# A change to a kernel

A Trainium2 kernel in raw Bass. Each change is traced through the code before it is run; then its result is given, and at the end why.

## The inputs

From the reference program:

~~~python
kernel_name = 'mk_gnn_resnorm_d4_gnn_r8_53d14e'
~~~

The reference program's inputs, by name, type and shape:

~~~text
x: float32 [12500, 64]
src: int32 [200000]
dst: int32 [200000]
edge_attr_32: float32 [200000, 32]
edge_type_32: int32 [200000]
L0_gnn_W1_l: float32 [64, 64]
L0_gnn_b1: float32 [64]
L0_gnn_W1_r: float32 [64, 64]
L0_gnn_W2_l: float32 [64, 64]
L0_gnn_b2: float32 [64]
L0_gnn_W2_r: float32 [64, 64]
L2_gnn_relation_emb: float32 [32, 64]
L2_gnn_W: float32 [128, 64]
L3_gnn_W1: float32 [96, 64]
L3_gnn_b1: float32 [64]
L3_gnn_W2: float32 [64, 64]
L3_gnn_b2: float32 [64]
~~~

## The kernel

This version passes the check below. Parts that the changes do not touch are left out, as marked.

~~~python
from contextlib import ExitStack
import concourse.bass as bass
from concourse import mybir
ALU = mybir.AluOpType
ACT = mybir.ActivationFunctionType
# ... lines 6 to 11 stand in the diff
D = 64
EA = 32
REL = 32
NB = 100
ROWS = P * NB
PAD_NODE = 98 * P
G = 7
J = 1568
JG = J // G
T = (P * J + 99 * (P - 1)) // P
TG = T // G
BIG = 1.0e30
# ... lines 24 to 26 left out
class Chain:
    def __init__(self, eng, sem):
        self.eng, self.sem, self.n, self.loop = eng, sem, 0, 0
    def inc(self, ins):
        ins.then_inc(self.sem, 1)
        self.n += 1
    def wait(self):
        self.eng.wait_ge(self.sem, self.loop + self.n)
    def link(self, ins):
        self.inc(ins)
        self.wait()
    def enter(self, i, steps):
        self.loop, self.steps, self.at = i * steps, steps, self.n
    def leave(self, trips):
        assert self.n - self.at == self.steps, (self.n - self.at, self.steps)
        self.loop = 0
        self.n = self.at + self.steps * trips
def build(nc, A, out, debug=None):
    with ExitStack() as ctx:
        def sb(name, shape, dt=F32):
            return ctx.enter_context(nc.sbuf_tensor(name, shape, dt))
        def sem(name):
            return ctx.enter_context(nc.semaphore(name))
# ... lines 50 to 62 stand in the diff
        small = sb("small", [P, 8])
        cnt = sb("cnt", [P, NB])
        base = sb("base", [P, NB])
# ... lines 66 to 75 stand in the diff
        rec_d = dram("rec_d", [P * T, 2 + EA])
        rec_s = dram("rec_s", [P * T, 3])
        table = [dram(f"table{i}", [ROWS, 96 if i >= 2 else D]) for i in range(4)]
        s_const = sem("s_const")
        s_dma = sem("s_dma")
        dma_n = [0]
        s_v = sem("s_v")
        vn = [0]
        s_nop = sem("s_nop")
        s_scat = [sem(f"s_scat{h}") for h in range(2)]
        s_st = [sem(f"s_st{h}") for h in range(2)]
        s_ea = [sem(f"s_ea{h}") for h in range(2)]
        s_rd = [sem(f"s_rd{h}") for h in range(2)]
        s_cp = [sem(f"s_cp{h}") for h in range(2)]
        s_ac = [sem(f"s_ac{h}") for h in range(2)]
        s_pe = sem("s_pe")
# ... lines 92 to 96 left out
        with nc.Block() as block:
            @block.gpsimd
            def _(pool):
# ... lines 100 to 119 left out
        def rank(o):
# ... lines 121 to 123 left out
            blkF, mask, scan, pos = view(1, 0), view(1, 1), view(1, 2), view(1, 3)
# ... lines 125 to 246 left out
                def load(i, h, first):
                    if not first:
                        sp.wait_ge(s_st[h], st0 + i)
                    sp.dma_start(M[h][:, 0:G * EA], ea_v[:, bass.ds((2 * i + h) * (G * EA), G * EA)]
                                 ).then_inc(s_ea[h], 16)
# ... lines 252 to 287 left out
        def readback(o):
# ... lines 289 to 293 left out
            rv = rec.rearrange("(p t) w -> p (t w)", p=P)
            def sync(sp):
                def load(i, h, first):
                    if not first:
                        sp.wait_ge(s_cp[h], c0 + i * PW)
                    sp.dma_start(buf[h], rv[:, bass.ds((2 * i + h) * (CT * W), CT * W)]).then_inc(s_rd[h], 16)
# ... lines 300 to 304 left out
            def vector(dve):
                with dve.Fori(0, trips, 1) as i:
                    for h in range(2):
# ... lines 308 to 312 left out
                        nc.vector.tensor_copy(loc[o][:, col], bF[:, :, 1]).then_inc(s_cp[h], 1)
                        if o == "s":
                            nc.vector.tensor_copy(rel[:, col], bF[:, :, 2]).then_inc(s_cp[h], 1)
            n_sort["rd"] += 16 * trips
            n_sort["cp"] += PW * trips
# ... lines 318 to 326 stand in the diff
        nv = [sb(f"nv{i}", [P, NB]) for i in range(3)]
        dinv = sb("dinv", [P, NB])
        s_lc, s_lt, s_la, s_lm, s_lo = (sem(n) for n in ("s_lc", "s_lt", "s_la", "s_lm", "s_lo"))
        lin_n = [0]
        def node_linear(inA, scale, inB, w, bias_ap, relu, dst):
            K = P if inB is not None else D
            base_n = lin_n[0]
            R = NB // 4
            with nc.Block() as block:
                @block.vector
                def _(dve):
# ... lines 338 to 352 left out
                    def finish(i):
# ... lines 354 to 356 left out
                        if bias_ap is not None:
                            ins = nc.vector.tensor_tensor(dst[:, b4, :], src, bias_ap.unsqueeze(1).to_broadcast([P, 4, D]), ALU.add)
                        else:
                            ins = nc.vector.tensor_copy(dst[:, b4, :], src)
# ... lines 361 to 369 left out
                def _(pe):
                    def blocks(i, first):
# ... lines 372 to 374 left out
                        for k in range(4):
                            last = nc.tensor.transpose(ps[0][:, k * P:(k + 1) * P], ct[:, k, :], ident[:])
# ... lines 377 to 380 left out
                        for k in range(4):
                            last = nc.tensor.matmul(ps[2][:, k * D:(k + 1) * D], ctT[0:K, k * P:(k + 1) * P], w,
# ... lines 383 to 388 left out
                def _(act):
                    def copy(i, first):
                        act.wait_ge(s_lt, base_n + i + 1)
                        if not first:
                            act.wait_ge(s_lm, base_n + i)
                        nc.scalar.copy(ctT[0:K, :], ps[0][0:K, :]).then_inc(s_la, 1)
                    copy(0, True)
                    with act.Fori(1, R, 1) as i:
                        copy(i, False)
# ... lines 398 to 401 left out
                def _(dve):
                    c = Chain(dve, s_v)
                    c.n = vn[0]
                    f(c)
                    vn[0] = c.n
# ... lines 407 to 413 left out
                def _(act):
                    nc.scalar.activation(r[:], v[:], ACT.Sqrt).then_inc(s_sq, 1)
# ... lines 416 to 455 left out
                def _(sp):
                    tv = tab.rearrange("(p b) w -> p b w", p=P)
                    for src, lo, hi in parts:
                        sp.dma_start(tv[:, :, lo:hi], src).then_inc(s_dma, 16)
                    sp.wait_ge(s_dma, dma_n[0] + 16 * len(parts))
# ... lines 461 to 463 left out
        s_oh, s_grp, s_acc, s_add = sem("s_oh"), sem("s_grp"), sem("s_acc"), sem("s_add")
        n_ix, n_pass, n_g, n_acc = [0], [0], [0], [0]
        R = TG // 2
        iota_b = iota_n[:, :].unsqueeze(1).to_broadcast([P, G, P])
        def tile_blocks(engine, o, g):
            return nc.values_load_multi_w_load_instructions(
                tblk[o][:, bass.ds(g * 8, G)], engines=[engine], min_val=0, max_val=NB - 1,
                skip_runtime_bounds_check_because="a tile's block is a count of buckets minus one")[1]
# ... lines 472 to 561 left out
            def _(sp):
                rank_sync(sp)
                scat_sync(sp)
            @block.gpsimd
            def _(pool):
                rank_pool(pool)
                scat_pool(pool)
# ... lines 569 to 571 left out
        _, scat_scalar, scat_pool = scatter("s")
# ... lines 573 to 582 left out
        with nc.Block() as block:
            @block.sync
            def _(sp):
# ... lines 586 to 610 left out
        if debug != "l0":
# ... lines 612 to 617 left out
            for layer in range(3):
# ... lines 619 to 628 left out
                l2norm(H, Z, H)
                vector_steps(l1_next)
            def l1_end(c):
# ... lines 632 to 638 stand in the diff
        run = [sb(f"run{h}", [P, G + 1]) for h in range(2)]
# ... lines 640 to 646 stand in the diff
        s_ix4 = [sem(f"s_iy{h}") for h in range(SL)]
        def need(eng, s, v):
# ... lines 649 to 672 stand in the diff
                def _(pool):
                    def step(t, u, turn):
                        pool_wait(pool, s_ix4[u], ix0[u] + turn + 1)
# ... lines 676 to 680 left out
                    for u in range(SL):
                        pool.wait_ge(s_ga[u], 16 * G * len(range(u, TG, SL)))
                @block.scalar
                def _(act):
                    def stage(g, u):
                        need(act, q["w"], b0 + g - SL + 1 if not isinstance(g, int) or g >= SL else 0)
                        nc.scalar.copy(nidx[u][:], far["s"][:, bass.ds(g * G, G)]).then_inc(s_ix4[u], 1)
                    def step(t, u, turn):
                        v = (u + 3) % SL
# ... lines 690 to 702 stand in the diff
                            act.wait_ge(q["arg"], b0 + t)
                            if there(t - 3):
                                act.wait_ge(s_grp, n_g[0] + t - 2)
                            Wv = M2[v % 2][:, 0:G * 65].rearrange("p (g w) -> p g w", w=65)
                            nc.scalar.activation(Wv[:, :, D], sc[v % 2][:], ACT.Exp).then_inc(q["ex"], 1)
                            act.wait_ge(q["ex"], b0 + t)
                            for k in range(G):
                                ins = nc.scalar.activation(Wv[:, k, 0:D], M4[v][:, k * 96:k * 96 + D], ACT.Copy,
                                                           scale=Wv[:, k, D:D + 1])
# ... lines 712 to 744 stand in the diff
                        if there(t + 1):
                            turn_onehots(t + 1, w)
# ... lines 747 to 754 stand in the diff
                        if there(t):
                            pe.wait_ge(q["v"], b0 + t + 1)
                            for k in range(G):
                                last = nc.tensor.transpose(ps[2 + k // 4][:, (k % 4) * P:(k % 4 + 1) * P],
                                                           V[u % 2][:, k * P:(k + 1) * P], ident[:])
# ... lines 760 to 765 stand in the diff
                                last = nc.tensor.matmul(ps[6 + v % 2][:, k * 65:(k + 1) * 65],
                                                        S4[v][:, k * P:(k + 1) * P],
                                                        M2[v % 2][:, k * 65:(k + 1) * 65], start=True, stop=True)
                            last.then_inc(s_grp, 1)
# ... lines 770 to 773 left out
                def _(dve):
                    c = Chain(dve, q["own"])
# ... lines 776 to 785 stand in the diff
                        tv = ty[:].rearrange("p (g r) -> p g r", r=REL)
                        uv = V2[:].rearrange("p (g r) -> p g r", r=REL)
# ... lines 788 to 791 left out
                        dve.wait_ge(s_ga[u], 16 * G * (turn + 1))
                        dve.wait_ge(q["p"], b0 + g + 1)
# ... lines 794 to 798 left out
                        if there(g - 2):
                            dve.wait_ge(q["ex"], b0 + g - 1)
# ... lines 801 to 803 left out
                        dve.wait_ge(q["mask"], b0 + g + 1)
                        Vv = V[u % 2].rearrange("p (g n) -> p g n", n=P)
                        nc.vector.tensor_tensor(Vv, Vv, s1[:].unsqueeze(2).to_broadcast([P, G, P]),
                                                ALU.add).then_inc(q["v"], 1)
                    def maxima(g, u):
                        new, old = run[u % 2], run[1 - u % 2]
                        dve.wait_ge(q["vt"], b0 + g + 1)
                        c.inc(nc.vector.tensor_copy(new[:, 0:1], old[:, G:G + 1]))
                        c.inc(nc.vector.tensor_reduce(mt[:, 0:4], ps[2][:, 0:512].rearrange("p (g n) -> p g n", n=P),
                                                      AX, ALU.max))
                        c.link(nc.vector.tensor_reduce(mt[:, 4:G], ps[3][:, 0:3 * P].rearrange("p (g n) -> p g n", n=P),
# ... lines 815 to 825 stand in the diff
                        if there(g + 2):
                            dve.wait_ge(q["p"], b0 + g + 3)
                        c.link(nc.vector.tensor_tensor(s1[:], s1[:], ps[4 + u % 2][:, 256:256 + G],
# ... lines 829 to 842 stand in the diff
                            onehot4(t + 1, (u + 1) % SL)
                        if there(t - 1):
                            maxima(t - 1, (u + 3) % SL)
                        if there(t):
                            scores(t, u, turn)
                        if there(t - 1):
# ... lines 849 to 861 stand in the diff
                nc.tensor.matmul(ps[0][0:D, 0:REL], wts["WT"][:, 0:D], wts["relT"][:], start=True, stop=True)
                nc.tensor.matmul(ps[0][0:D, REL:2 * REL], wts["WT"][:, D:2 * D], wts["relT"][:], start=True,
                                 stop=True).then_inc(s_pe, 1)
            @block.vector
            def _(dve):
                dve.wait_ge(s_pe, pen[0] + 1)
                nc.vector.tensor_copy(pq_w[:], ps[0][0:D, 0:2 * REL]).then_inc(s_v, 1)
                dve.wait_ge(s_v, vn[0] + 1)
# ... lines 870 to 875 stand in the diff
            c.link(nc.vector.tensor_copy(row.rearrange("p (g w) -> p g w", w=G),
                                         tblk["s"].rearrange("p (g w) -> p g w", w=8)[:, :, 0:G]))
# ... lines 878 to 880 left out
        with nc.Block() as block:
            CH = 476
            @block.tensor
            def _(pe):
                for n, k in enumerate(range(0, T, CH)):
                    w = min(CH, T - k)
                    nc.tensor.matmul(ps[n][:, 0:w], ones[0:1, :], nodes[4][0:1, T + k:T + k + w], start=True,
                                     stop=True).then_inc(s_pe, 1)
            @block.vector
            def _(dve):
                for n, k in enumerate(range(0, T, CH)):
                    w = min(CH, T - k)
                    dve.wait_ge(s_pe, pen[0] + n + 1)
                    nc.vector.tensor_scalar(fresh[:, k:k + w], ps[n][:, 0:w], -BIG, None, ALU.mult)
        pen[0] += 4
        for hop in range(2):
            node_linear(Y, None, None, pq_w[:], None, False, Z)
# ... lines 898 to 907 stand in the diff
                c.link(nc.vector.tensor_tensor(Z, acc[:, :, 0:D], bc(nv[0]), ALU.mult))
                c.link(nc.vector.tensor_tensor(Y, Y, Z, ALU.add))
# ... lines 910 to 913 left out
        with nc.Block() as block:
            @block.sync
            def _(sp):
                sp.dma_start(X, table[2].rearrange("(p b) w -> p b w", p=P)[:, :, 0:D]).then_inc(s_dma, 16)
                sp.wait_ge(s_dma, dma_n[0] + 16)
        dma_n[0] += 16
# ... lines 920 to 1041 stand in the diff
        vector_steps(l3_end)
        layernorm(Y, H, X)
        with nc.Block() as block:
            @block.sync
            def _(sp):
                sp.dma_start(out[0:97 * P, :].rearrange("(b p) w -> p b w", p=P), X[:, 0:97, :]).then_inc(s_dma, 16)
                sp.dma_start(out[97 * P:NODES, :], X[0:NODES - 97 * P, 97, :]).then_inc(s_dma, 16)
                sp.wait_ge(s_dma, dma_n[0] + 32)
# ... lines 1050 to 1083 left out
~~~

## The check

Each version is built for the chip and then run in the instruction-level simulator with its race detector on. The run must end, and the outputs must be finite and agree with the reference within bounds. A version can fail by a data race, a semaphore race, a deadlock, NaN or inf, wrong values, a read of memory that it has not written, or a refusal by the build. The simulator fills memory that was never written with NaN and refuses most reads of bytes that still belong to an earlier tile.

## Change 1, to the kernel above

~~~diff
--- before.py
+++ after.py
@@ -6,6 +6,7 @@
 AX = mybir.AxisListType.X
 F32 = mybir.dt.float32
 I32 = mybir.dt.int32
+BF16 = mybir.dt.bfloat16
 P = 128
 NODES = 12500
 EDGES = 200000
@@ -50,13 +51,16 @@
         def dram(name, shape, dt=F32):
             return nc.dram_tensor(name, shape, dt, kind="Internal").ap()
         NA = NB * D
-        nodes = [sb(f"nodes{i}", [P, NB * (D + 1) if i == 3 else NA]) for i in range(5)]
+        nodes12 = sb("nodes12", [P, 2 * NA])
+        nodes = [sb("nodes0", [P, NA]), nodes12[:, 0:NA], nodes12[:, NA:2 * NA], sb("nodes3", [P, NB * (D + 1)]),
+                 sb("nodes4", [P, NA])]
         far = {o: sb(f"far_{o}", [P, T], I32) for o in "ds"}
         loc = {o: sb(f"loc_{o}", [P, T]) for o in "ds"}
         rel = sb("rel", [P, T])
         tblk_sb = sb("tblk", [33, TG * 8], I32)
         tblk = {"d": tblk_sb[0:1, :], "s": tblk_sb[32:33, :]}
         ident = sb("ident", [P, P])
+        ident16 = sb("ident16", [P, P], BF16)
         before = sb("before", [P, P])
         ones = sb("ones", [P, P])
         iota_n = sb("iota_n", [P, P])
@@ -66,10 +70,11 @@
         S = [sb(f"S{h}", [P, G * P]) for h in range(2)]
         ST = [sb(f"ST{h}", [P, G * P]) for h in range(2)]
         M = [sb(f"M{h}", [P, G * 96]) for h in range(2)]
-        spare = [nodes[0][:, k * (G * P):(k + 1) * (G * P)] for k in range(7)]
-        S4 = [S[0][:], S[1][:], spare[0], spare[1]]
-        ST4 = [ST[0][:], ST[1][:], spare[2], spare[3]]
-        M4 = [M[0][:], M[1][:], spare[4][:, 0:G * 96], spare[5][:, 0:G * 96]]
+        GP = G * P
+        ST16 = [ST[k // 2][:].bitcast(BF16)[:, (k % 2) * GP:(k % 2 + 1) * GP] for k in range(4)]
+        def slots(array):
+            s16 = [array[:, 2 * GP:4 * GP].bitcast(BF16)[:, k * GP:(k + 1) * GP] for k in range(4)]
+            return [S[0][:], S[1][:], array[:, 0:GP], array[:, GP:2 * GP]], s16, array[:, 4 * GP:NA]
         M2 = [sb(f"M2{h}", [P, G * 65]) for h in range(2)]
         nidx = [sb(f"nidx{h}", [P, G], I32) for h in range(4)]
         ps = [ctx.enter_context(nc.psum_tensor(f"ps{i}", [P, 512], F32)) for i in range(8)]
@@ -318,9 +323,11 @@
             return sync, vector
         acc = nodes[3][:, 0:NB * (D + 1)].rearrange("p (b w) -> p b w", w=D + 1)
         X, H, Y, Z = (nodes[i][:, 0:NA].rearrange("p (b w) -> p b w", w=D) for i in (0, 1, 2, 4))
-        ct = sb("ct", [P, 4, P])
-        ctT = sb("ctT", [P, 512])
-        wts = {n: sb(f"w_{n}", list(A[n].shape)) for n in ("w0a", "w0b", "w3a", "w3b", "w3c", "WT", "relT")}
+        work = sb("work", [P, 2 * 8 * (D + 1)])
+        ct_words, ctT_words = work[:, 0:8 * (D + 1)], work[:, 8 * (D + 1):]
+        ct = ct_words[:, 0:4 * P].rearrange("p (b w) -> p b w", w=P)
+        ctT = ctT_words[:, 0:4 * P]
+        wts = {n: sb(f"w_{n}", list(A[n].shape)) for n in ("w0a", "w0b", "w3a", "w3c", "WT", "relT")}
         bias = {n: sb(f"b_{n}", [P, D]) for n in ("b0a", "b0b", "b3a")}
         pq_w = sb("pq_w", [D, 2 * REL])
         rcnt = cnt
@@ -632,7 +639,10 @@
                 c.link(nc.vector.scalar_tensor_tensor(out=Y, in0=Y, scalar=0.25, in1=X, op0=ALU.mult, op1=ALU.add))
             vector_steps(l1_end)
             layernorm(Y, H, X)
-        V = [sb("V0", [P, G * P])[:], spare[6]]
+        V0 = sb("V0", [P, GP])
+        run3 = [sb(f"run3_{h}", [P, 3, G], BF16) for h in range(2)]
+        rest = sb("rest", [P, G])
+        sums = [w.rearrange("p (g w) -> p g w", w=D + 1) for w in (ct_words, ctT_words)]
         ty = sb("ty", [P, G * REL])
         sc = [sb(f"sc{h}", [P, G]) for h in range(2)]
         mt = sb("mt", [P, G])
@@ -640,7 +650,7 @@
         fac = [sb(f"fac{h}", [P, G]) for h in range(2)]
         fresh = far["d"][:].bitcast(F32)
         s_at = {n: sem("s_at_" + n) for n in ("st", "stc", "p", "mask", "v", "vt", "max", "me", "arg", "ex", "w", "agg",
-                                              "fac", "own", "acc")}
+                                              "fac", "own", "acc", "s32", "out")}
         n_at = [0, 0]
         SL = 4
         ga4 = [[sem(f"s_gb{n}_{h}") for h in range(SL)] for n in range(2)]
@@ -649,24 +659,29 @@
             if not isinstance(v, int) or v > 0:
                 eng.wait_ge(s, v)
         def schedule(eng, step, extra, enter=None, leave=None):
-            for t in range(2):
+            PEEL = SL + 2
+            for t in range(PEEL):
                 step(t, t % SL, t // SL)
-            LOOPS = (TG - 2) // SL - 1
+            LOOPS = (TG - PEEL) // SL - 1
             with eng.Fori(0, LOOPS, 1) as i:
                 if enter:
                     enter(i)
                 for u in range(SL):
-                    step(i * SL + (2 + u), (2 + u) % SL, i + (2 + u) // SL)
+                    step(i * SL + (PEEL + u), (PEEL + u) % SL, i + (PEEL + u) // SL)
             if leave:
                 leave(LOOPS)
-            for t in range(2 + SL * LOOPS, TG + extra):
+            for t in range(PEEL + SL * LOOPS, TG + extra):
                 step(t, t % SL, t // SL)
         def there(t, lo=0, hi=TG):
             return not isinstance(t, int) or lo <= t < hi
-        def attention_pass(hop, tab, Pn):
+        def attention_pass(hop, tab, P3):
+            S4, S16, more = slots(nodes[0])
+            V = [V0[:], more[:, 0:GP]]
+            M4 = [M[0][:], M[1][:], more[:, GP:GP + G * 96], more[:, GP + G * 96:GP + 2 * G * 96]]
             s_ga = ga4[hop]
             q = s_at
             b0, own0 = n_at
+            turned = ps[0][:].bitcast(BF16)[:, 0:GP]
             ix0 = [hop * len(range(u, TG, SL)) for u in range(SL)]
             with nc.Block() as block:
                 @block.gpsimd
@@ -690,13 +705,15 @@
                         w = (u + 1) % SL
                         if there(t + 1):
                             act.wait_ge(q["st"], b0 + t + 2)
-                            nc.scalar.copy(ST4[w][:, 0:512], ps[0][:, 0:512]).then_inc(q["stc"], 1)
-                            nc.scalar.copy(ST4[w][:, 512:G * P], ps[1][:, 0:G * P - 512]).then_inc(q["stc"], 1)
+                            nc.scalar.copy(ST16[w], turned).then_inc(q["stc"], 1)
                             act.wait_ge(s_oh, n_g[0] + t + 2)
                             if there(t - 1):
                                 act.wait_ge(q["vt"], b0 + t)
-                            nc.scalar.activation(V[w % 2], S4[w], ACT.Copy, bias=-BIG,
+                            nc.scalar.activation(V[w % 2], S16[w], ACT.Copy, bias=-BIG,
                                                  scale=BIG).then_inc(q["mask"], 1)
+                            if there(t - 3):
+                                act.wait_ge(s_grp, n_g[0] + t - 2)
+                            nc.scalar.copy(S4[w], S16[w]).then_inc(q["s32"], 1)
                         if there(t - 1):
                             act.wait_ge(q["max"], b0 + t)
                             nc.scalar.activation(fac[v % 2][:], fac[v % 2][:], ACT.Exp).then_inc(q["fac"], 1)
@@ -712,33 +729,45 @@
                             ins.then_inc(q["w"], 1)
                             if there(t + 3):
                                 stage(t + 3, v)
+                        if there(t - 2):
+                            x = (u + 2) % SL
+                            g = t - 2
+                            blk = tile_blocks(mybir.EngineType.Activation, "s", g)
+                            act.wait_ge(q["acc"], b0 + t - 1)
+                            for k in range(G):
+                                ins = nc.scalar.copy(acc[:, bass.ds(blk[k], 1), :],
+                                                     sums[x % 2][:, k + 1:k + 2, :])
+                            ins.then_inc(q["out"], 1)
                     def stage_first(act):
                         act.wait_ge(q["st"], b0 + 1)
-                        nc.scalar.copy(ST4[0][:, 0:512], ps[0][:, 0:512]).then_inc(q["stc"], 1)
-                        nc.scalar.copy(ST4[0][:, 512:G * P], ps[1][:, 0:G * P - 512]).then_inc(q["stc"], 1)
+                        nc.scalar.copy(ST16[0], turned).then_inc(q["stc"], 1)
                         act.wait_ge(s_oh, n_g[0] + 1)
-                        nc.scalar.activation(V[0], S4[0], ACT.Copy, bias=-BIG, scale=BIG).then_inc(q["mask"], 1)
+                        nc.scalar.activation(V[0], S16[0], ACT.Copy, bias=-BIG, scale=BIG).then_inc(q["mask"], 1)
+                        nc.scalar.copy(S4[0], S16[0]).then_inc(q["s32"], 1)
                     for g in range(SL):
                         stage(g, g)
                     stage_first(act)
-                    schedule(act, step, 1)
+                    schedule(act, step, 2)
                 @block.tensor
                 def _(pe):
                     def turn_onehots(g, u):
                         pe.wait_ge(s_oh, n_g[0] + g + 1)
-                        need(pe, q["stc"], 2 * (b0 + g))
+                        need(pe, q["stc"], b0 + g)
                         for k in range(G):
-                            last = nc.tensor.transpose(ps[k // 4][:, (k % 4) * P:(k % 4 + 1) * P],
-                                                       S4[u][:, k * P:(k + 1) * P], ident[:])
+                            last = nc.tensor.transpose(turned[:, k * P:(k + 1) * P],
+                                                       S16[u][:, k * P:(k + 1) * P], ident16[:])
                         last.then_inc(q["st"], 1)
                     def near_part(g, u):
                         blk = tile_blocks(mybir.EngineType.PE, "s", g)
-                        pe.wait_ge(q["stc"], 2 * (b0 + g + 1))
+                        pe.wait_ge(q["stc"], b0 + g + 1)
                         if there(g - 2):
                             pe.wait_ge(q["v"], b0 + g - 1)
                         for k in range(G):
-                            last = nc.tensor.matmul(ps[4 + u % 2][:, k * REL:(k + 1) * REL], ST4[u][:, k * P:(k + 1) * P],
-                                                    Pn[:, bass.ds(blk[k], 1), 0:REL], start=True, stop=True)
+                            for j in range(3):
+                                last = nc.tensor.matmul(ps[4 + u % 2][:, k * REL:(k + 1) * REL],
+                                                        ST16[u][:, k * P:(k + 1) * P],
+                                                        P3[:, bass.ds(blk[k], 1), j * REL:(j + 1) * REL],
+                                                        start=(j == 0), stop=(j == 2))
                         last.then_inc(q["p"], 1)
                     def step(t, u, turn):
                         v, w = (u + 3) % SL, (u + 1) % SL
@@ -747,8 +776,10 @@
                         if there(t - 1):
                             pe.wait_ge(q["max"], b0 + t)
                             for k in range(G):
-                                last = nc.tensor.matmul(ps[4 + v % 2][:, 256 + k:257 + k], ST4[v][:, k * P:(k + 1) * P],
-                                                        run[v % 2][:, k + 1:k + 2], start=True, stop=True)
+                                for j in range(3):
+                                    last = nc.tensor.matmul(ps[4 + v % 2][:, 256 + k:257 + k],
+                                                            ST16[v][:, k * P:(k + 1) * P],
+                                                            run3[v % 2][:, j, k:k + 1], start=(j == 0), stop=(j == 2))
                             last.then_inc(q["me"], 1)
                         if there(t + 1):
                             near_part(t + 1, w)
@@ -760,6 +791,7 @@
                             last.then_inc(q["vt"], 1)
                         if there(t - 1):
                             pe.wait_ge(q["w"], b0 + t)
+                            pe.wait_ge(q["s32"], b0 + t)
                             if there(t - 3):
                                 pe.wait_ge(q["acc"], b0 + t - 2)
                             for k in range(G):
@@ -776,10 +808,10 @@
                     c.n = own0
                     def onehot4(g, u):
                         if there(g - SL):
-                            dve.wait_ge(s_grp, n_g[0] + g - SL + 1)
-                            dve.wait_ge(q["mask"], b0 + g - SL + 1)
+                            dve.wait_ge(q["s32"], b0 + g - SL + 1)
+                            dve.wait_ge(q["st"], b0 + g - SL + 1)
                         near = loc["s"][:, bass.ds(g * G, G)].unsqueeze(2).to_broadcast([P, G, P])
-                        nc.vector.tensor_tensor(S4[u].rearrange("p (g n) -> p g n", g=G), iota_b, near,
+                        nc.vector.tensor_tensor(S16[u].rearrange("p (g n) -> p g n", g=G), iota_b, near,
                                                 ALU.is_equal).then_inc(s_oh, 1)
                     def scores(g, u, turn):
                         Mv = M4[u].rearrange("p (g w) -> p g w", w=96)
@@ -815,11 +847,13 @@
                                                        AX, ALU.max))
                         fr = fresh[:, bass.ds(g * G, G)]
                         c.link(nc.vector.tensor_tensor_scan(new[:, 1:G + 1], fr, mt[:], new[:, 0:1], ALU.add, ALU.max))
-                        if there(g - 2):
-                            dve.wait_ge(q["acc"], b0 + g - 1)
-                        c.link(nc.vector.tensor_tensor(fac[u % 2][:], new[:, 0:G], fr, ALU.add))
-                        nc.vector.tensor_tensor(fac[u % 2][:], fac[u % 2][:], new[:, 1:G + 1],
-                                                ALU.subtract).then_inc(q["max"], 1)
+                        r3 = run3[u % 2]
+                        c.inc(nc.vector.tensor_tensor(fac[u % 2][:], new[:, 0:G], fr, ALU.add))
+                        c.link(nc.vector.tensor_copy(r3[:, 0, :], new[:, 1:G + 1]))
+                        c.inc(nc.vector.tensor_tensor(fac[u % 2][:], fac[u % 2][:], new[:, 1:G + 1], ALU.subtract))
+                        c.link(nc.vector.tensor_tensor(rest[:], new[:, 1:G + 1], r3[:, 0, :], ALU.subtract))
+                        c.link(nc.vector.tensor_copy(r3[:, 1, :], rest[:]))
+                        nc.vector.tensor_tensor(r3[:, 2, :], rest[:], r3[:, 1, :], ALU.subtract).then_inc(q["max"], 1)
                     def exponents(g, u):
                         s1 = sc[u % 2]
                         dve.wait_ge(q["me"], b0 + g + 1)
@@ -829,14 +863,16 @@
                                                        ALU.subtract))
                         nc.vector.tensor_scalar(s1[:], s1[:], 0.0, None, ALU.min).then_inc(q["arg"], 1)
                     def accumulate(g, u):
-                        blk = tile_blocks(mybir.EngineType.DVE, "s", g)
+                        R0, R1 = sums[1 - u % 2], sums[u % 2]
+                        if there(g - 2):
+                            dve.wait_ge(q["out"], b0 + g - 1)
+                        c.link(nc.vector.tensor_copy(R1[:, 0, :], R0[:, G, :]))
                         dve.wait_ge(q["fac"], b0 + g + 1)
                         dve.wait_ge(s_grp, n_g[0] + g + 1)
                         for k in range(G):
-                            a = acc[:, bass.ds(blk[k], 1), :]
                             c.link(nc.vector.scalar_tensor_tensor(
-                                out=a, in0=a, scalar=fac[u % 2][:, k:k + 1],
-                                in1=ps[6 + u % 2][:, k * 65:(k + 1) * 65].unsqueeze(1), op0=ALU.mult, op1=ALU.add))
+                                out=R1[:, k + 1, :], in0=R1[:, k, :], scalar=fac[u % 2][:, k:k + 1],
+                                in1=ps[6 + u % 2][:, k * 65:(k + 1) * 65], op0=ALU.mult, op1=ALU.add))
                         dve.sem_inc(q["acc"], 1)
                     def step(t, u, turn):
                         if there(t + 1):
@@ -849,13 +885,19 @@
                             exponents(t - 1, (u + 3) % SL)
                         if there(t - 2):
                             accumulate(t - 2, (u + 2) % SL)
-                    steps = SL * (1 + 4 + 3 + 2 + 1 + G)
+                    steps = SL * (5 + 9 + 1 + 1 + G)
                     onehot4(0, 0)
                     schedule(dve, step, 2, lambda i: c.enter(i, steps), lambda n: c.leave(n))
                     n_at[1] = c.n
             n_g[0] += TG
             n_at[0] += TG
         V2 = sb("V2", [P, G * REL])
+        acc3 = nodes[3][:, 0:NB * 3 * REL // 2].bitcast(BF16).rearrange("p (b w) -> p b w", w=3 * REL)
+        def split3(c, a, parts):
+            c.link(nc.vector.tensor_copy(parts[0], a))
+            c.link(nc.vector.tensor_tensor(a, a, parts[0], ALU.subtract))
+            c.link(nc.vector.tensor_copy(parts[1], a))
+            c.link(nc.vector.tensor_tensor(parts[2], a, parts[1], ALU.subtract))
         with nc.Block() as block:
             @block.tensor
             def _(pe):
@@ -870,6 +912,7 @@
         pen[0] += 1
         vn[0] += 1
         def l2_start(c):
+            c.inc(nc.vector.tensor_copy(ident16[:], ident[:]))
             c.inc(nc.vector.tensor_copy(Y, X))
             c.inc(nc.vector.tensor_copy(H, X))
             row = nodes[4][0:1, 0:T]
@@ -898,10 +941,15 @@
             t2 = table[2 + hop]
             store_table(t2, [(Y, 0, D), (Z[:, :, REL:2 * REL], D, D + REL)])
             def hop_start(c):
+                near, near3 = Z[:, :, 0:REL], acc3[:, :, :]
+                split3(c, near, [near3[:, :, j * REL:(j + 1) * REL] for j in range(3)])
+                words = NB * 3 * REL // 2
+                c.link(nc.vector.tensor_copy(nodes[4][:, 0:words], nodes[3][:, 0:words]))
                 clear_acc(c)
+                c.inc(nc.vector.memset(sums[1], 0.0))
                 c.link(nc.vector.memset(run[1][:], -BIG))
             vector_steps(hop_start)
-            attention_pass(hop, t2, Z)
+            attention_pass(hop, t2, nodes[4][:, 0:NB * 3 * REL // 2].bitcast(BF16).rearrange("p (b w) -> p b w", w=3 * REL))
             def hop_sum(c):
                 c.link(nc.vector.tensor_scalar(nv[0][:, :], acc[:, :, D], 1e-30, None, ALU.max))
                 c.link(nc.vector.reciprocal(nv[0][:], nv[0][:]))
@@ -920,122 +968,198 @@
         vector_steps(lambda c: c.link(nc.vector.tensor_tensor(Y, X, H, ALU.add)))
         layernorm(Y, H, X)
         EW = G * (2 + EA)
-        eb = [M[0][:, h * EW:(h + 1) * EW] for h in range(2)]
-        eT, hT, uc = V[0], ST[1][0:D + 1, :], M[1][:, 0:G * D]
-        q3 = {n: sem("s_m_" + n) for n in ("eb", "eb1", "st", "stc", "uc", "h", "hc", "m", "mc")}
-        s_eb = [q3["eb"], q3["eb1"]]
-        def edge_mlp_pass(U):
+        KE = 3 * EA
+        hT = [V0[0:D + 1, :], work[0:D + 1, 0:GP]]
+        w_ea = sb("w_ea", [KE, D])
+        w_ea3 = [sb(f"w_ea3_{j}", [KE, D], BF16) for j in range(3)]
+        q3 = {n: sem("s_m_" + n) for n in ("eb0", "eb1", "eb2", "eb3", "own", "split", "st", "et", "s32", "uc", "h", "hc",
+                                           "m", "mc", "run", "out")}
+        s_eb = [q3[f"eb{k}"] for k in range(4)]
+        def edge_mlp_pass(U3):
             q = q3
+            S4, S16, more = slots(nodes[4])
+            eb = [more[:, k * EW:(k + 1) * EW] for k in range(4)]
+            at = 4 * EW
+            HE = G * KE // 2
+            e16 = [more[:, at + k * HE:at + (k + 1) * HE].bitcast(BF16).rearrange("p (g w) -> p g w", w=KE)
+                   for k in range(2)]
+            at += 2 * HE
+            eT = [more[0:KE, at + k * (GP // 2):at + (k + 1) * (GP // 2)].bitcast(BF16) for k in range(2)]
+            assert at + GP <= NA - 4 * GP
+            UW = 3 * D // 2
+            uc = [M[k][:, 0:G * UW] for k in range(2)]
+            uc16 = [w.bitcast(BF16).rearrange("p (g w) -> p g w", w=3 * D) for w in uc]
+            U3w = U3.rearrange("p (b w) -> p b w", w=UW)
+            turned = ps[0][:].bitcast(BF16)[:, 0:GP]
+            e_turned = ps[1][0:KE, :].bitcast(BF16)[:, 0:GP]
             rv = rec_d.rearrange("(p t) w -> p (t w)", p=P)
-            WR = 2 + EA
+            g0 = n_g[0]
             with nc.Block() as block:
                 @block.sync
                 def _(sp):
-                    def load(i, h, first):
-                        g = 2 * i + h
-                        if not first:
-                            sp.wait_ge(q["st"], g - 1)
-                        sp.dma_start(eb[h], rv[:, bass.ds(g * (G * WR), G * WR)]).then_inc(s_eb[h], 16)
-                    for h in range(2):
-                        load(0, h, True)
-                    with sp.Fori(1, R, 1) as i:
-                        for h in range(2):
-                            load(i, h, False)
+                    def step(t, u, turn):
+                        if there(t - SL):
+                            sp.wait_ge(q["split"], t - SL + 1)
+                        sp.dma_start(eb[u], rv[:, bass.ds(t * EW, EW)]).then_inc(s_eb[u], 16)
+                    for t in range(4):
+                        step(t, t, 0)
+                    with sp.Fori(1, TG // SL, 1) as i:
+                        for u in range(SL):
+                            step(i * SL + u, u, i)
+                    for t in range(TG // SL * SL, TG):
+                        step(t, t % SL, t // SL)
                 @block.vector
                 def _(dve):
-                    onehot(dve, "d", 0, 0, True)
-                    onehot(dve, "d", 0, 1, True)
-                    add_tiles(dve, "d", 0, 0, ps[7])
-                    with dve.Fori(1, R, 1) as i:
-                        onehot(dve, "d", i, 0, False)
-                        add_tiles(dve, "d", i - 1, 1, ps[7])
-                        onehot(dve, "d", i, 1, False)
-                        add_tiles(dve, "d", i, 0, ps[7])
-                    add_tiles(dve, "d", R - 1, 1, ps[7])
+                    c = Chain(dve, q["own"])
+                    def one_hots(g, u):
+                        if there(g - SL):
+                            dve.wait_ge(q["s32"], g - SL + 1)
+                            dve.wait_ge(q["st"], g - SL + 1)
+                        near = loc["d"][:, bass.ds(g * G, G)].unsqueeze(2).to_broadcast([P, G, P])
+                        nc.vector.tensor_tensor(S16[u].rearrange("p (g n) -> p g n", g=G), iota_b, near,
+                                                ALU.is_equal).then_inc(s_oh, 1)
+                    def split(g, u, turn):
+                        dve.wait_ge(s_eb[u], 16 * (turn + 1))
+                        if there(g - 2):
+                            dve.wait_ge(q["st"], g - 1)
+                        a = eb[u].rearrange("p (g w) -> p g w", w=2 + EA)[:, :, 2:2 + EA]
+                        part = [e16[u % 2][:, :, j * EA:(j + 1) * EA] for j in range(3)]
+                        r = V2[:].rearrange("p (g w) -> p g w", w=EA)
+                        c.link(nc.vector.tensor_copy(part[0], a))
+                        c.link(nc.vector.tensor_tensor(r, a, part[0], ALU.subtract))
+                        c.link(nc.vector.tensor_copy(part[1], r))
+                        nc.vector.tensor_tensor(part[2], r, part[1], ALU.subtract).then_inc(q["split"], 1)
+                    def accumulate(g, u):
+                        blk = tile_blocks(mybir.EngineType.DVE, "d", g)
+                        dve.wait_ge(s_grp, g0 + g + 1)
+                        for k in range(G):
+                            a = acc[:, bass.ds(blk[k], 1), :]
+                            c.link(nc.vector.tensor_tensor(a, a, ps[6 + u % 2][:, k * 65:(k + 1) * 65].unsqueeze(1),
+                                                           ALU.add))
+                        dve.sem_inc(s_acc, 1)
+                    def step(t, u, turn):
+                        w = (u + 1) % SL
+                        if there(t + 1):
+                            one_hots(t + 1, w)
+                            split(t + 1, w, turn + (u + 1) // SL)
+                        if there(t - 3):
+                            accumulate(t - 3, w)
+                    one_hots(0, 0)
+                    split(0, 0, 0)
+                    steps = SL * (3 + G)
+                    schedule(dve, step, 3, lambda i: c.enter(i, steps), lambda n: c.leave(n))
                 @block.scalar
                 def _(act):
-                    def group(i, h, first):
-                        g = 2 * i + h
+                    def copies(g, u):
                         blk = tile_blocks(mybir.EngineType.Activation, "d", g)
-                        if not first:
-                            act.wait_ge(q["h"], g)
+                        if there(g - 2):
+                            act.wait_ge(q["h"], g - 1)
+                            act.sem_inc(q["run"], 1)
                         for k in range(G):
-                            nc.scalar.copy(uc[:, k * D:(k + 1) * D].unsqueeze(1),
-                                           U[:, bass.ds(blk[k], 1), :]).then_inc(q["uc"], 1)
+                            ins = nc.scalar.copy(uc[u % 2][:, k * UW:(k + 1) * UW].unsqueeze(1),
+                                                 U3w[:, bass.ds(blk[k], 1), :])
+                        ins.then_inc(q["uc"], 1)
                         act.wait_ge(q["st"], g + 1)
-                        nc.scalar.copy(ST[0][:, 0:512], ps[0][:, 0:512]).then_inc(q["stc"], 1)
-                        nc.scalar.copy(ST[0][:, 512:G * P], ps[1][:, 0:G * P - 512]).then_inc(q["stc"], 1)
-                        nc.scalar.copy(eT[0:EA, 0:512], ps[2][0:EA, 0:512]).then_inc(q["stc"], 1)
-                        nc.scalar.copy(eT[0:EA, 512:G * P], ps[3][0:EA, 0:G * P - 512]).then_inc(q["stc"], 1)
-                        act.wait_ge(q["h"], g + 1)
-                        if not first:
-                            act.wait_ge(q["m"], g)
-                        nc.scalar.activation(hT[0:D, 0:512], ps[4][0:D, 0:512], ACT.Relu).then_inc(q["hc"], 1)
-                        nc.scalar.activation(hT[0:D, 512:G * P], ps[5][0:D, 0:G * P - 512], ACT.Relu).then_inc(q["hc"], 1)
-                        act.wait_ge(q["m"], g + 1)
-                        if not first:
-                            act.wait_ge(s_grp, n_g[0] + g)
-                        nc.scalar.activation(M2[0][:, 0:G * 65].rearrange("p (g w) -> p g w", w=65)[:, :, 0:D],
-                                             ps[6][:, 0:G * D].rearrange("p (g w) -> p g w", w=D),
-                                             ACT.Relu).then_inc(q["mc"], 1)
-                    group(0, 0, True)
-                    group(0, 1, False)
-                    with act.Fori(1, R, 1) as i:
-                        for h in range(2):
-                            group(i, h, False)
+                        nc.scalar.copy(ST16[u], turned).then_inc(q["et"], 1)
+                        nc.scalar.copy(eT[u % 2], e_turned).then_inc(q["et"], 1)
+                        if there(g - SL):
+                            act.wait_ge(s_grp, g0 + g - SL + 1)
+                        nc.scalar.copy(S4[u], S16[u]).then_inc(q["s32"], 1)
+                    def step(t, u, turn):
+                        w, v = (u + 1) % SL, (u + 3) % SL
+                        if there(t + 1):
+                            copies(t + 1, w)
+                        if there(t):
+                            act.wait_ge(q["h"], t + 1)
+                            if there(t - 2):
+                                act.wait_ge(q["m"], t - 1)
+                            nc.scalar.activation(hT[u % 2][0:D, 0:512], ps[2][0:D, 0:512],
+                                                 ACT.Relu).then_inc(q["hc"], 1)
+                            nc.scalar.activation(hT[u % 2][0:D, 512:GP], ps[3][0:D, 0:GP - 512],
+                                                 ACT.Relu).then_inc(q["hc"], 1)
+                        if there(t - 1):
+                            act.wait_ge(q["m"], t)
+                            if there(t - 3):
+                                act.wait_ge(s_grp, g0 + t - 2)
+                            nc.scalar.activation(M2[v % 2][:, 0:G * 65].rearrange("p (g w) -> p g w", w=65)[:, :, 0:D],
+                                                 ps[4][:, 0:G * D].rearrange("p (g w) -> p g w", w=D),
+                                                 ACT.Relu).then_inc(q["mc"], 1)
+                    copies(0, 0)
+                    schedule(act, step, 1)
                 @block.tensor
                 def _(pe):
-                    def group(i, h, first):
-                        g = 2 * i + h
-                        pe.wait_ge(s_oh, n_g[0] + g + 1)
-                        pe.wait_ge(s_eb[h], 16 * (i + 1))
-                        if not first:
-                            pe.wait_ge(q["stc"], 4 * g)
+                    def turn_over(g, u):
+                        pe.wait_ge(s_oh, g0 + g + 1)
+                        pe.wait_ge(q["split"], g + 1)
+                        if there(g - 1):
+                            pe.wait_ge(q["et"], 2 * g)
                         for k in range(G):
-                            nc.tensor.transpose(ps[k // 4][:, (k % 4) * P:(k % 4 + 1) * P],
-                                                S[h][:, k * P:(k + 1) * P], ident[:])
+                            nc.tensor.transpose(turned[:, k * P:(k + 1) * P], S16[u][:, k * P:(k + 1) * P], ident16[:])
                         for k in range(G):
-                            last = nc.tensor.transpose(ps[2 + k // 4][0:EA, (k % 4) * P:(k % 4 + 1) * P],
-                                                       eb[h][:, k * WR + 2:(k + 1) * WR], ident[:])
+                            last = nc.tensor.transpose(e_turned[:, k * P:(k + 1) * P], e16[u % 2][:, k, :], ident16[:])
                         last.then_inc(q["st"], 1)
-                        pe.wait_ge(q["stc"], 4 * (g + 1))
-                        pe.wait_ge(q["uc"], G * (g + 1))
-                        if not first:
-                            pe.wait_ge(q["hc"], 2 * g)
-                        for k in range(G):
-                            o_ap = ps[4 + k // 4][0:D, (k % 4) * P:(k % 4 + 1) * P]
-                            nc.tensor.matmul(o_ap, uc[:, k * D:(k + 1) * D], ST[0][:, k * P:(k + 1) * P],
-                                             start=True, stop=False)
-                            last = nc.tensor.matmul(o_ap, wts["w3b"][:], eT[0:EA, k * P:(k + 1) * P],
-                                                    start=False, stop=True)
-                        last.then_inc(q["h"], 1)
-                        pe.wait_ge(q["hc"], 2 * (g + 1))
-                        if not first:
-                            pe.wait_ge(q["mc"], g)
-                        for k in range(G):
-                            last = nc.tensor.matmul(ps[6][:, k * D:(k + 1) * D], hT[:, k * P:(k + 1) * P],
-                                                    wts["w3c"][:], start=True, stop=True)
-                        last.then_inc(q["m"], 1)
-                        pe.wait_ge(q["mc"], g + 1)
-                        if not first:
-                            pe.wait_ge(s_acc, n_acc[0] + g)
-                        for k in range(G):
-                            last = nc.tensor.matmul(ps[7][:, k * 65:(k + 1) * 65], S[h][:, k * P:(k + 1) * P],
-                                                    M2[0][:, k * 65:(k + 1) * 65], start=True, stop=True)
-                        last.then_inc(s_grp, 1)
-                    group(0, 0, True)
-                    group(0, 1, False)
-                    with pe.Fori(1, R, 1) as i:
-                        for h in range(2):
-                            group(i, h, False)
+                    def step(t, u, turn):
+                        w, v, x = (u + 1) % SL, (u + 3) % SL, (u + 2) % SL
+                        if there(t + 1):
+                            turn_over(t + 1, w)
+                        if there(t):
+                            pe.wait_ge(q["et"], 2 * (t + 1))
+                            pe.wait_ge(q["uc"], t + 1)
+                            if there(t - 1):
+                                pe.wait_ge(q["hc"], 2 * t)
+                            for k in range(G):
+                                o_ap = ps[2 + k // 4][0:D, (k % 4) * P:(k % 4 + 1) * P]
+                                for j in range(3):
+                                    nc.tensor.matmul(o_ap, uc16[u % 2][:, k, j * D:(j + 1) * D],
+                                                     ST16[u][:, k * P:(k + 1) * P], start=(j == 0), stop=False)
+                                for j in range(3):
+                                    last = nc.tensor.matmul(o_ap, w_ea3[j][:], eT[u % 2][:, k * P:(k + 1) * P],
+                                                            start=False, stop=(j == 2))
+                            last.then_inc(q["h"], 1)
+                        if there(t - 1):
+                            pe.wait_ge(q["hc"], 2 * t)
+                            if there(t - 2):
+                                pe.wait_ge(q["mc"], t - 1)
+                            for k in range(G):
+                                last = nc.tensor.matmul(ps[4][:, k * D:(k + 1) * D], hT[v % 2][:, k * P:(k + 1) * P],
+                                                        wts["w3c"][:], start=True, stop=True)
+                            last.then_inc(q["m"], 1)
+                        if there(t - 2):
+                            pe.wait_ge(q["mc"], t - 1)
+                            pe.wait_ge(q["s32"], t - 1)
+                            if there(t - 4):
+                                pe.wait_ge(s_acc, n_acc[0] + t - 3)
+                            for k in range(G):
+                                last = nc.tensor.matmul(ps[6 + x % 2][:, k * 65:(k + 1) * 65],
+                                                        S4[x][:, k * P:(k + 1) * P],
+                                                        M2[x % 2][:, k * 65:(k + 1) * 65], start=True, stop=True)
+                            last.then_inc(s_grp, 1)
+                    turn_over(0, 0)
+                    schedule(pe, step, 2)
             n_g[0] += TG
+            n_acc[0] += TG
+        with nc.Block() as block:
+            @block.sync
+            def _(sp):
+                for j in range(3):
+                    sp.dma_start(w_ea[j * EA:(j + 1) * EA, :], A["w3b"]).then_inc(s_dma, 16)
+                sp.wait_ge(s_dma, dma_n[0] + 48)
+        dma_n[0] += 48
         node_linear(X, None, None, wts["w3a"][:], bias["b3a"][:], False, Z)
         def l3_start(c):
             clear_acc(c)
-            c.inc(nc.vector.memset(hT[D:D + 1, :], 1.0))
-            c.inc(nc.vector.memset(M2[0][:, 0:G * 65].rearrange("p (g w) -> p g w", w=65)[:, :, D], 1.0))
+            for h in range(2):
+                c.inc(nc.vector.memset(hT[h][D:D + 1, :], 1.0))
+                c.inc(nc.vector.memset(M2[h][:, 0:G * 65].rearrange("p (g w) -> p g w", w=65)[:, :, D], 1.0))
+            split3(c, w_ea[:], [w[:] for w in w_ea3])
+            c.inc(nc.vector.memset(w_ea3[1][2 * EA:KE, :], 0.0))
+            c.inc(nc.vector.memset(w_ea3[2][EA:2 * EA, :], 0.0))
+            c.inc(nc.vector.memset(w_ea3[2][2 * EA:KE, :], 0.0))
+            split3(c, Z, [u3[:, :, j * D:(j + 1) * D] for j in range(3)])
+        U3 = nodes12[:, 0:NB * 3 * D // 2]
+        u3 = U3.bitcast(BF16).rearrange("p (b w) -> p b w", w=3 * D)
         vector_steps(l3_start)
-        edge_mlp_pass(Z)
+        edge_mlp_pass(U3)
         def l3_end(c):
             c.link(nc.vector.tensor_tensor(Y, acc[:, :, 0:D], bc(rcnt), ALU.mult))
             c.link(nc.vector.scalar_tensor_tensor(out=Y, in0=X, scalar=2.0, in1=Y, op0=ALU.mult, op1=ALU.add))
~~~

### Trace

1. Hunks in order.
- BF16 name.
- `nodes12` holds nodes[1] and nodes[2]; `ident16` added.
- `ST16` on ST[0..1]; `slots(array)` cuts S4, S16 and `more`.
- `work` replaces ct and ctT; w3b leaves `wts`.
- V0, run3, rest, sums; sems s32 and out.
- `schedule` peels 6; the attention setup binds slots and `turned` (ps[0]).
- ACT: one turned copy, s32 copy, new copy of sums into acc, extra 2.
- PE: bf16 transposes, three-part matmuls into ps[4..5].
- DVE: onehot4 waits, run3 split, accumulate into sums, steps; acc3, split3.
- l2_start fills ident16; hop_start splits Z into nodes[4].
- Edge pass rewritten: slots on nodes[4], four eb buffers, banks 0 to 4 and 6 to 7; w_ea DMAs; l3_start; U3 on nodes12.

2. Sizes. T = (200704 + 12573)//128 = 1666, TG = 238, GP = 896, NA = 6400. `slots`: 0:1792 fp32, 1792:3584 as four bf16 slots of 896, `more` has 2816 words. Attention uses 896 + 672 + 672 = 2240. Edge: 4·238 = 952, two of 336 gives 1624, two of 448 gives 2520; the assert compares 2520 with 2816. `work` is 1040 words: two of 520 = 8·65, and hT[1] takes 896. U3 is 9600 of 12800. `turned` is 1792 B of a 2048 B bank. All fit.

3. SBUF bytes per partition. nodes 128400; far, loc, rel 33320; tblk 7616; four squares 2048; S, ST, M 19712; M2 3640; nidx, small, cnt, base 944; work 4160; weights about 1664; bias and pq_w 1024; nv and dinv 1600; V0 3584; ty and V2 1792; sc, mt, run, fac 204; ident16 256; run3 and rest 112; w_ea and w_ea3 640. Sum about 210716, against 224 − 16, about 208 KiB. Growth is about 0.8 KiB. About 2 KiB remain for allocations in left-out lines, which cannot be counted.

4. Schedule. PEEL = 6, LOOPS = 232//4 − 1 = 57; the loop covers t = 6..233, the tail runs from 234. In the loop t−4 is at least 2 and t+3 at most 236, below 238, so `there` returning true for a symbolic t holds everywhere. Slots (6+u)%4 and turn i + (6+u)//4 agree with t.

5. DVE chain. maxima: copy, two reduces, scan, fac, r3[0], fac, rest, r3[1] = 9. exponents 1, accumulate 1 + 7. The old constant 1+4+3+2+1 = 11 minus old maxima 5 and exponents 1 leaves 5 for scores. New 5+9+1+1+G agrees. Edge: split 3 and G adds, as `3 + G`.

6. Are S16 slots reused too early? onehot4(g) waits `q["s32"]` and `q["st"]` for g−4. On ACT the mask activation precedes the s32 copy, and ACT is strict FIFO, so s32 covers it. S4[w] is written after `s_grp` for t−3, the tile four before. ST16[w] is written after st for t+1, whose transposes follow me(t−3) in PE program order. Each reuse has its wait.

7. Banks 4 and 5. near_part(t+1) and me(t−1) share a bank. exponents(t−1) waits `q["p"]` ≥ b0+g+3 with g = t−1, so near_part(t+1) has finished; near_part(t+3) needs v(t+1), later on DVE. The three matmuls per k finish before the next start; clearing bits leaves data, per the Trainium skill's PSUM page. me's groups at columns 256+k are likewise sequential.

8. The removed acc wait in maxima. fac[u%2] was last read by accumulate(g−2), fully linked at DVE step g; maxima(g) is step g+1. run3 was read by me(g−2), waited in exponents(g−2). Before `q["max"]` the fac subtract is inside the chain, and the `rest` link waits for it. These hold.

9. sums. For g = 0, R0 = sums[1], whose last group hop_start clears. accumulate(g) waits out ≥ b0+g−1, the ACT copy of g−2 from the same buffer. ACT waits acc ≥ b0+t−1, meaning tile t−2, and sem_inc follows linked operations. Several ACT copies hit one acc block with no wait between; they are writes on one FIFO engine and the last one is the intended value. The Trainium skill's DRAIN warning concerns reads after writes, not this pair.

10. Is the running sum reset at a new block? With fresh = −BIG and an edge in the tile, fac = exp(about −1e30) = 0. For a node with no edge in the first tile, mt = −BIG and new = −BIG, so fac's argument is (m − BIG) + BIG = 0 and fac = 1: the earlier block's sum survives. The next tile holding an edge gives exp(−BIG − m) = 0 and drops it. Only a node with no edge at all keeps a foreign sum, where the old acc gave 0. 200000 edges over 12500 nodes average 16; if drawn uniformly, the expected number of such real nodes is about 12500·e⁻¹⁶ = 0.0014. Pad rows are not output. The drawing of the edges is not printed, so this stays a risk.

11. Attention deadlock check at a middle t. ACT step t ends on acc(t−2), from DVE step t. That needs p(t+1), from stc(t+1), issued at the top of ACT step t; me(t−1) needs max(t−1), earlier on DVE; grp(t−2) is PE step t−1. Out(t−4) is ACT step t−2. No cycle. At t = 239 ACT copies tile 237, the last.

12. Arithmetic. Three bf16 parts cover 24 mantissa bits, one-hots are exact, PSUM is fp32. hop_start splits Z in place after its far half was stored, then copies 4800 words to nodes[4] before clear_acc; each is linked. ident16 is written in l2_start before any use. fp32 word copies of bf16 pairs have finite high halves; at worst a subnormal word, negligible.

13. Edge pass. The load loop covers 4..235, then 236 and 237, one semaphore per slot, each waiting split(t−4). e16 reuse waits st(g−2). eT(g−2) is read at PE step g−2, before turn_over(g). uc waits h(g−2); hT waits m(t−2); M2 waits grp(t−3); ps[4] waits mc; ps[6..7] wait s_acc for t−4. `run` is incremented and never awaited. ACT step t needs st(t+1), PE step t, which needs et(t) from the step before; grp(t−3) comes from PE step t−1 after mc(t−3). It advances.

14. Edge data. w_ea3 after memsets gives w0(e0+e1+e2) + w1(e0+e1) + w2·e0, memset starts 32 and 64. uc16 has all three parts. U3 overlays H and Y, which l3_end and layernorm rewrite; X in nodes[0] stays. Row D of hT is set to 1 on both slots, at partition 64.

15. Weighing. No certain fault stands. Remaining risks are the carry of step 10, hidden space, the back-to-back ACT writes, and left-out code naming w3b. The riskiest new access is the ACT read of `sums`, closed by `act.wait_ge(q["acc"], b0 + t - 1)` and `dve.wait_ge(q["out"], b0 + g - 1)`. The forecast is a pass.

Verdict before the run: it passes the check (chance of passing: 75 in 100).

### Result

The version failed with a data race.

~~~text
RaceCondition: Single-core race (core 0)
WRITE(nodes3) without proper synchronization with prior op WRITE(nodes3) which is Activation instruction #2428, but this WRITE is only synchronized with Activation instructions through #2426.
Prior Instruction I-5326 : ACT TensorCopy out=[dt.float32@nodes3_set:R[Activation_tmp_5331][[6500, 128], [1, 65]]] in=[dt.float32@work_set+65:[[1040, 128], [1, 65]]] 
Current Instruction I-5333 : ACT TensorCopy out=[dt.float32@nodes3_set:R[Activation_tmp_5338][[6500, 128], [1, 65]]] in=[dt.float32@work_set+130:[[1040, 128], [1, 65]]] 
~~~

## Trying a fix

Both named instructions are ACT copies from `sums` into `acc`, which lies on `nodes3`. The sources, `work` +65 and +130, are entries k = 0 and k = 1 of `sums[0]`. I-5333 writes while the prior write I-5326, Activation #2428, is unconfirmed; its waits reach only #2426. Neighbouring tiles often share a block, so both name the same 65 words. The change's copy loop has no wait between copies and increments `q["out"]` once per tile. Step 9 saw this pair and excused it by FIFO order, but issue order does not confirm the earlier write. The tile boundary has the same hole: the acc wait for tile g leads back only to out of tile g-2, leaving tile g-1's copies uncovered. The repair must order every copy behind its predecessor, within and across tiles. Counting each copy in `q["out"]` does both; DVE's threshold must scale with it.

~~~diff
--- before.py
+++ after.py
@@ -736,7 +736,7 @@
                             act.wait_ge(q["acc"], b0 + t - 1)
                             for k in range(G):
-                                ins = nc.scalar.copy(acc[:, bass.ds(blk[k], 1), :],
-                                                     sums[x % 2][:, k + 1:k + 2, :])
-                            ins.then_inc(q["out"], 1)
+                                need(act, q["out"], G * (b0 + g) + k)
+                                nc.scalar.copy(acc[:, bass.ds(blk[k], 1), :],
+                                               sums[x % 2][:, k + 1:k + 2, :]).then_inc(q["out"], 1)
                     def stage_first(act):
                         act.wait_ge(q["st"], b0 + 1)
@@ -866,5 +866,5 @@
                         R0, R1 = sums[1 - u % 2], sums[u % 2]
                         if there(g - 2):
-                            dve.wait_ge(q["out"], b0 + g - 1)
+                            dve.wait_ge(q["out"], G * (b0 + g - 1))
                         c.link(nc.vector.tensor_copy(R1[:, 0, :], R0[:, G, :]))
                         dve.wait_ge(q["fac"], b0 + g + 1)
~~~

Copy k of tile g now waits for all G·(b0+g)+k earlier copies, so overlapping writes are ordered inside a tile, across tiles and in the second hop. DVE waits for all seven copies of tile g-2, as before. The count ends at 3332, and ACT waits only on its own earlier copies, so no cycle arises. Risks are register use by the symbolic thresholds and a second fault later in the rewritten edge pass, whose printed waits recount cleanly. Chance of passing: 80 in 100.

The patched version passed the check.

The run confirms that ordering each copy behind the one before removes the race, and no second fault appeared; the patched version was not run on a chip. The patch cures the fault and keeps the change. It gives up the overlap of consecutive ACT copies, also where their blocks differ. No run tested the wait across tiles apart from the wait inside a tile. The printed lines show no other place to mend. Two sentences before the run need correcting. The two sources are rows 1 and 2 of `sums[0]`, which the loop reads for k = 0 and k = 1. The hole at the tile boundary was stated too widely: in each step t that has it, the wait on `q["ex"]` is for an `Exp` that ACT issues after the copies of tile t-3, so it covers them before tile t-2 is copied, just as an increment on a tile's last copy covers its seven copies. Only the last step, t = 239, lacks that wait, and there the `acc` wait leaves the copies of tile 236 uncovered.

## Why change 1 failed

The rule that decides the case comes from the message: a write on ACT must be synchronized with the earlier ACT write of the same bytes, even though one engine issues both. An increment on the last copy of a tile orders a consumer behind the tile, but puts nothing between its copies.

Before the change DVE accumulated straight into `acc`, and `c.link` made each group wait for the one before.

Whether a chip is harmed is unclear: the Trainium skill's TensorE page calls the ACT queue strict FIFO and its ScalarE page says that back-to-back ACTIVATEs overlap, and the run in the simulator does not settle what two such writes leave.

The trace in hindsight. Step 9 reached the exact place and closed it wrongly: "they are writes on one FIFO engine and the last one is the intended value." It took FIFO issue as completion order and as enough for the race detector. It was right that the DRAIN warning concerns reads after writes, but it then took the absence of a warning for two writes as permission. The printed code hinted otherwise: the replaced DVE accumulation linked every group, and ACT itself waits on `q["ex"]` between its own `Exp` and the scaled copies, though that pair is a read after a write. Step 15 listed "the back-to-back ACT writes" as a risk, yet named the `sums` read, which is guarded, as the riskiest access.

Step 10's carried sum for a node without edges remains in the patched version, which did not fail on it. The chain counts in step 5 and the sizes in step 2 recount correctly.

To carry over. When a per-group accumulation becomes a run of plain copies to register-held offsets that can coincide, check that some wait, its own or one already passed, or an explicit drain orders each write behind the completion of earlier writes to the same bytes, within a tile and across tiles; one increment on the last copy of a tile orders a consumer behind the tile but puts nothing between its copies, and in-order issue of such copies does not satisfy the race detector.
